# Graph neural network message passing over sorted and unsorted edges

A Trainium2 kernel in Tile, and a series of changes to it. Each change is traced through the code, then its result is given.

The kernel sorts edges by target window into 37 tiles of 128 slots. `on_cells` takes this sorted path when `cells_i` allows it, and otherwise runs `run_blocks` over unsorted edges. The edge update of layer 2 runs in `over_pairs`: each `For_i` trip handles `PG` = 7 window pairs in eight rounds of eleven steps, with a new pair in `hidden`, `activate` and `output` beside an old pair in `features` and `to_targets`. A pair has ten chunks of up to four blocks of 128 columns; SP prefetches their features into `ft` tiles, PE accumulates in PSUM banks tagged `po`, ScalarE applies Silu and copies, and VectorE builds the one-hot rows and adds residuals. `manual_schedule` lists PE, DVE, Activation and SP, so these keep code order, while semaphores and slot releases order the data between engines.

## The inputs

The reference program's inputs, by name, type and shape:

~~~text
x: float32 [12500, 16]
src: int32 [412500]
dst: int32 [412500]
edge_attr_8: float32 [412500, 8]
edge_weight: float32 [412500]
node_vec1: float32 [12500, 1]
L0_gnn_W_msg_tp: float32 [16, 8, 16]
L0_gnn_W_msg_lin: float32 [16, 16]
L0_gnn_W_upd_tp: float32 [16, 16, 16]
L0_gnn_W_upd_lin: float32 [16, 16]
L1_gnn_weight_matrix: float32 [8, 16, 16]
L1_gnn_bias: float32 [16]
L2_gnn_node_enc_w0: float32 [16, 64]
L2_gnn_node_enc_b0: float32 [64]
L2_gnn_node_enc_w1: float32 [64, 64]
L2_gnn_node_enc_b1: float32 [64]
L2_gnn_node_enc_g: float32 [64]
L2_gnn_node_enc_beta: float32 [64]
L2_gnn_edge_enc_w0: float32 [8, 64]
L2_gnn_edge_enc_b0: float32 [64]
L2_gnn_edge_enc_w1: float32 [64, 64]
L2_gnn_edge_enc_b1: float32 [64]
L2_gnn_edge_enc_g: float32 [64]
L2_gnn_edge_enc_beta: float32 [64]
L2_gnn_edge_blk_w0: float32 [2, 192, 64]
L2_gnn_edge_blk_b0: float32 [2, 64]
L2_gnn_edge_blk_w1: float32 [2, 64, 64]
L2_gnn_edge_blk_b1: float32 [2, 64]
L2_gnn_edge_blk_g: float32 [2, 64]
L2_gnn_edge_blk_beta: float32 [2, 64]
L2_gnn_node_blk_w0: float32 [2, 128, 64]
L2_gnn_node_blk_b0: float32 [2, 64]
L2_gnn_node_blk_w1: float32 [2, 64, 64]
L2_gnn_node_blk_b1: float32 [2, 64]
L2_gnn_node_blk_g: float32 [2, 64]
L2_gnn_node_blk_beta: float32 [2, 64]
L2_gnn_dec_w0: float32 [64, 64]
L2_gnn_dec_b0: float32 [64]
L2_gnn_dec_w1: float32 [64, 16]
L2_gnn_dec_b1: float32 [16]
L3_gnn_W1: float32 [32, 16]
L3_gnn_b1: float32 [32]
L3_gnn_W2: float32 [16, 32]
L3_gnn_b2: float32 [16]
~~~

## The kernel

This version passes the check below. Parts that the changes do not touch are left out, as marked.

~~~python
import math
from contextlib import ExitStack, contextmanager
import concourse.bass as bass
import concourse.tile as tile
from concourse import bass_isa, mybir
from concourse.bass import ds
from concourse.bass_types import dram_disjoint_views
from concourse.masks import make_identity
from concourse._compat import with_exitstack
F32 = mybir.dt.float32
BF16 = mybir.dt.bfloat16
I32 = mybir.dt.int32
U8 = mybir.dt.uint8
AF = mybir.ActivationFunctionType
ALU = mybir.AluOpType
AX = mybir.AxisListType
P = 128
TS = 16
BLK = P * TS
REP = 4
EPS = 1e-5
CELLS = 128
CAP = 32
TC = CELLS * CAP // P
TO = 5
TT = TC + TO
TL = 35
WORDS = 16
W_EW, W_ONE, W_LS, W_LD, W_SRC, W_DST = 8, 9, 10, 11, 12, 13
NONE = 255.0
GROUPS = [(0, 8), (8, 8), (16, 8), (24, 8), (32, TO)]
CHUNKS = [(t, min(4, TT - t)) for t in range(0, TT, 4)]
PG = 7
SG = 49
PARTS = [(0, 16), (16, 16), (32, TO)]
LAG = 5
CG = 14
MAGIC = 12582912.0
RSQRT_SEED = 0x5F3759DF
@with_exitstack
def tile_gnn(ctx: ExitStack, tc: tile.TileContext, a: dict, out: bass.AP):
    nc = tc.nc
    v, sc, pe, gp, sp = nc.vector, nc.scalar, nc.tensor, nc.gpsimd, nc.sync
    NP = a["x"].shape[0]
    C = NP // P
    NB = a["src"].shape[0] // BLK
    ND = NP // P
    E = a["edges"]
    RM = TT * P
    assert C * CELLS == NP and ND % CG == 0 and ND % SG == 0
    consts = ctx.enter_context(tc.tile_pool(name="consts", bufs=1))
    keep = ctx.enter_context(tc.tile_pool(name="keep", bufs=1))
    dram = ctx.enter_context(tc.tile_pool(name="dram", bufs=1, space=bass.MemoryType.DRAM))
    @contextmanager
    def banks(**bufs):
        with tc.tile_pool(name="psum", bufs=1, space=bass.MemoryType.PSUM) as pool:
# ... lines 57 to 60 left out
    def bank(tag):
        pool, bufs = now[0]
        return pool.tile([P, 512], F32, name=tag, bufs=bufs[tag])
    ident = consts.tile([P, P], F32, name="ident")
    make_identity(nc, ident)
    iota_row = consts.tile([P, P], F32, name="iota_row")
    gp.iota(iota_row, pattern=[[1, P]], base=0, channel_multiplier=0,
            allow_small_or_imprecise_dtypes=True)
    spare_row = consts.tile([P, 1], F32, name="spare_row")
    gp.iota(spare_row, pattern=[[0, 1]], base=NP, channel_multiplier=1,
            allow_small_or_imprecise_dtypes=True)
    earlier = consts.tile([P, P], F32, name="earlier")
# ... lines 73 to 75 left out
    iota_bf = consts.tile([P, P], BF16, name="iota_bf")
    v.tensor_copy(iota_bf, iota_row)
    iota_col = consts.tile([P, 1], F32, name="iota_col")
    gp.iota(iota_col, pattern=[[0, 1]], base=0, channel_multiplier=1, allow_small_or_imprecise_dtypes=True)
    minus_col = consts.tile([P, 1], F32, name="minus_col")
    v.tensor_scalar(minus_col, iota_col, -1.0, None, op0=ALU.mult)
    one_col = consts.tile([P, 1], F32, name="one_col")
    v.memset(one_col, 1.0)
    ones_r = consts.tile([P, P], BF16, name="ones_r")
    v.memset(ones_r, 0.0)
    v.memset(ones_r[0:3, :], 1.0)
    sel16 = consts.tile([P, 16], F32, name="sel16")
# ... lines 88 to 90 left out
    ones3 = consts.tile([3, P], BF16, name="ones3")
    v.memset(ones3, 1.0)
    def row_bc(src, n, parts=P):
        return bass.AP(tensor=src.tensor, offset=src.offset, ap=[[0, parts], [1, n]])
    def load_w(name, src, rows, cols):
        t = consts.tile([rows, cols], F32, name=name)
        sp.dma_start(t, src)
        return t
    def load_b(name, src, n):
        t = consts.tile([P, n], F32, name=name)
        sp.dma_start(t, row_bc(src, n))
        return t
    def center(t, n):
        m = consts.tile([t.shape[0], 1], F32, name="row_mean", bufs=2)
# ... lines 105 to 107 left out
    def pair_diag(name, src, centered):
        d = consts.tile([P, P], F32, name=name)
        two = consts.tile([P, 64], F32, name=name + "_2")
        v.memset(d, 0.0)
        sp.dma_start(two[0:64, :], src)
        sp.dma_start(two[64:128, :], src)
        if centered:
            center(two, 64)
        v.tensor_copy(d[0:64, 0:64], two[0:64, :])
        v.tensor_copy(d[64:128, 64:128], two[64:128, :])
        return d
    def bias_rows(name, src, centered):
        b = consts.tile([3, 64], F32, name=name + "_f")
        sp.dma_start(b, row_bc(src, 64, 3))
        if centered:
            center(b, 64)
        part = consts.tile([3, 3, 64], BF16, name=name + "_p")
        back = consts.tile([3, 64], F32, name=name + "_b")
        acc = consts.tile([3, 64], F32, name=name + "_a")
        for k in range(3):
            v.tensor_copy(part[:, k, :], b)
            v.tensor_copy(back, part[:, k, :])
            v.tensor_sub(b, b, back)
            if k == 0:
                v.tensor_scalar(acc, back, ident[0:3, 0:1], None, op0=ALU.mult)
            else:
                v.scalar_tensor_tensor(acc, back, ident[0:3, k:k + 1], acc, op0=ALU.mult, op1=ALU.add)
        r = consts.tile([P, 8, 64], BF16, name=name)
        v.memset(r, 0.0)
        v.tensor_copy(r[0:3], acc[:, None, :].to_broadcast([3, 8, 64]))
        return r.rearrange("p t f -> p (t f)")
    def rsqrt(y, s, n, pool, scale, eps):
        t = pool.tile([P, n], F32, name="rs_t")
# ... lines 141 to 144 left out
        for _ in range(3):
            v.tensor_mul(t, y, y)
            v.tensor_mul(t, t, s)
            v.scalar_tensor_tensor(y, t, 1.5, y, op0=ALU.add, op1=ALU.mult)
    def bc_last(t, n):
        return t[:, :, None].to_broadcast([t.shape[0], t.shape[1], n])
    def bc_mid(t, m):
        return t[:, None, :].to_broadcast([t.shape[0], m, t.shape[1]])
    wmsg = load_w("wmsg", a["L0_gnn_W_msg_tp"].rearrange("i j h -> i (j h)"), 16, 128)
    v.tensor_scalar(wmsg, wmsg, 1.0 / math.sqrt(16 * 8), None, op0=ALU.mult)
    wmsg_hj = consts.tile([16, 128], F32, name="wmsg_hj")
# ... lines 156 to 163 left out
    w1c = consts.tile([P, 16], F32, name="w1c")
# ... lines 165 to 176 left out
    ee_w0 = consts.tile([P, 8, 64], F32, name="ee_w0")
# ... lines 178 to 181 left out
    ec_w0 = consts.tile([P, 8, 64], F32, name="ec_w0")
# ... lines 183 to 186 left out
    ec_w0 = ec_w0.rearrange("p t f -> p (t f)")
    ee_b0 = bias_rows("ee_b0", a[p2 + "edge_enc_b0"], False)
    ee_w1 = pair_diag("ee_w1", a[p2 + "edge_enc_w1"], True)
    ee_b1 = bias_rows("ee_b1", a[p2 + "edge_enc_b1"], True)
    ee_g = load_b("ee_g", a[p2 + "edge_enc_g"], 64)
    ee_be = load_b("ee_be", a[p2 + "edge_enc_beta"], 64)
    def twice(name, src):
        t = consts.tile([P, 1], F32, name=name)
# ... lines 195 to 200 left out
    for s in range(2):
        w0, f = a[p2 + "edge_blk_w0"][s], {}
        f["w0e"] = pair_diag(f"eb_w0e{s}", w0[0:64, :], False)
        f["w0sd"] = consts.tile([64, 128], F32, name=f"eb_w0sd{s}")
        sp.dma_start(f["w0sd"][:, 0:64], w0[64:128, :])
        sp.dma_start(f["w0sd"][:, 64:128], w0[128:192, :])
        f["b0"] = load_b(f"eb_b0{s}", a[p2 + "edge_blk_b0"][s], 64)
        f["w1"] = pair_diag(f"eb_w1{s}", a[p2 + "edge_blk_w1"][s], True)
        f["w1x"] = consts.tile([P, P], F32, name=f"eb_w1x{s}")
        v.memset(f["w1x"], 0.0)
        sp.dma_start(f["w1x"][0:64, 64:128], f["w1"][64:128, 64:128])
        sp.dma_start(f["w1x"][64:128, 0:64], f["w1"][0:64, 0:64])
        f["b1"] = bias_rows(f"eb_b1{s}", a[p2 + "edge_blk_b1"][s], True)
        f["g"] = load_b(f"eb_g{s}", a[p2 + "edge_blk_g"][s], 64)
        f["be"] = load_b(f"eb_be{s}", a[p2 + "edge_blk_beta"][s], 64)
# ... lines 216 to 219 left out
        f["b0"] = load_b(f"nb_b0{s}", a[p2 + "node_blk_b0"][s], 64)
        f["w1"] = load_w(f"nb_w1{s}", a[p2 + "node_blk_w1"][s], 64, 64)
        center(f["w1"], 64)
        f["b1"] = load_b(f"nb_b1{s}", a[p2 + "node_blk_b1"][s], 64)
        center(f["b1"], 64)
        f["g"] = load_b(f"nb_g{s}", a[p2 + "node_blk_g"][s], 64)
        f["be"] = load_b(f"nb_be{s}", a[p2 + "node_blk_beta"][s], 64)
        nb.append(f)
    eb[0]["sum_be"], eb[1]["sum_be"] = consts.tile([P, 64], F32, name="sum_be"), eb[1]["be"]
    v.tensor_add(eb[0]["sum_be"], eb[0]["be"], ee_be)
    be0 = twice("eb_be2", a[p2 + "edge_blk_beta"][0])
    be_w0e = consts.tile([P, 64], F32, name="be_w0e")
    with banks(**usual):
        pb0 = bank("pa")
        pe.matmul(pb0[:, 0:64], lhsT=be0[0:64, :].to_broadcast([64, P]), rhs=eb[1]["w0e"][0:64, 0:64], start=True,
# ... lines 235 to 244 left out
    t_msg = dram.tile([NP, 128], F32, name="t_msg")
    t_l1 = dram.tile([NP, 128], F32, name="t_l1")
    t_src = [dram.tile([NP, 64], F32, name=f"t_src{s}") for s in range(2)]
    t_dst = [dram.tile([NP, 64], F32, name=f"t_dst{s}") for s in range(2)]
    t_gc = [dram.tile([NP, 16], F32, name=f"t_gc{s}") for s in range(2)]
    g_l0 = [dram.tile([NP + P, 16], F32, name=f"g_l0{r}") for r in range(REP)]
    g_l1 = dram.tile([NP + P, 17], F32, name="g_l1")
    g_l2 = [dram.tile([NP + P, 64], F32, name=f"g_l2{s}") for s in range(2)]
    g_gc = [dram.tile([NP + P, 16], F32, name=f"g_gc{s}") for s in range(2)]
    e_keep = dram.tile([NB, P, TS * 64], F32, name="e_keep")
    cells = nc.dram_tensor("cells", [ND * RM + SG * TL * P, WORDS], F32).ap()
    t_h = dram.tile([NP, 16], F32, name="t_h")
    g_e = dram.tile([NP, 64], F32, name="g_e")
    e_feat = [dram.tile([ND // 2, P, TT * P], F32, name=f"e_feat{s}") for s in range(2)]
    t_node = dram.tile([NP, 64], F32, name="t_node")
    slot_lo = nc.dram_tensor("slot_lo", [ND, 2 * TT * P], U8).ap()
    t_acc = dram.tile([NP, 16], F32, name="t_acc")
    m_over = dram.tile([ND, P, TO * 16], F32, name="m_over")
    def rows(t):
        return t[0:NP, :].rearrange("(p c) d -> p c d", c=C)
    X = keep.tile([P, C, 16], F32, name="X")
    H = keep.tile([P, C, 16], F32, name="H")
    DIS = keep.tile([P, C], F32, name="DIS")
    sp.dma_start(X, a["x"].rearrange("(p c) d -> p c d", c=C))
    with tc.tile_pool(name="prep", bufs=1) as wk:
        zero = wk.tile([P, (C + 1) * 64], F32, name="zero")
# ... lines 271 to 273 left out
    cells_i = keep.tile([1, 1], I32, name="cells_i")
    est_i = keep.tile([1, P], I32, name="est_i")
    tall = keep.tile([P, 2], F32, name="tall")
    deg = keep.tile([P, ND], F32, name="deg")
    cur = keep.tile([P, 1], F32, name="cur")
    def window_starts(wk):
        n = NB * TS
        di = wk.tile([P, n], I32, name="ws_di")
        sp.dma_start(di, a["dst"].rearrange("(p j) -> p j", p=P))
        v.tensor_single_scalar(di, di, 7, op=ALU.arith_shift_right)
        df = wk.tile([P, n], F32, name="ws_df")
        v.tensor_copy(df, di)
        est = wk.tile([P, P], F32, name="ws_est")
        part = wk.tile([P, P], F32, name="ws_part")
        hit = wk.tile([P, n], F32, name="ws_hit")
        at = wk.tile([P, 4], F32, name="ws_at")
        num = wk.tile([P, 4], F32, name="ws_num")
# ... lines 291 to 297 left out
        every = wk.tile([P, P], F32, name="ws_every")
# ... lines 299 to 304 left out
    def sort_edges():
        with tc.tile_pool(name="ws", bufs=1) as wk:
            window_starts(wk)
        with tc.tile_pool(name="so1", bufs=1) as one, tc.tile_pool(name="so", bufs=2) as ed, \
                banks(acc=4, po=1, pc=1, pl=2):
            k = {}
            k["empty"] = one.tile([P, TT, WORDS], F32, name="empty")
            v.memset(k["empty"], 0.0)
            v.memset(k["empty"][:, :, W_LS:W_LD + 1], NONE)
            k["tri"] = one.tile([P, P], BF16, name="tri")
# ... lines 315 to 317 left out
            k["ones_bf"] = one.tile([P, P], BF16, name="ones_bf")
            v.memset(k["ones_bf"], 1.0)
            k["ones_f"] = one.tile([P, P], F32, name="ones_f")
            v.memset(k["ones_f"], 1.0)
            k["before"] = one.tile([P, TL, TL], F32, name="before")
# ... lines 323 to 325 left out
            k["dump"] = one.tile([P, TL], F32, name="dump")
# ... lines 327 to 330 left out
            nought = one.tile([P, 512], BF16, name="nought")
# ... lines 332 to 337 left out
            k["parted"] = [one.tile([P, TC, 4, 16], F32, name=f"parted{b}") for b in range(2)]
# ... lines 339 to 402 left out
            ok = one.tile([1, 1], F32, name="ok")
            v.tensor_scalar(ok, tall[0:1, 0:1], float(E), None, op0=ALU.is_equal)
            v.scalar_tensor_tensor(cells_i, tall[0:1, 1:2], float(TO * P), ok, op0=ALU.is_le, op1=ALU.mult)
            got = ed.tile([C, CELLS, 16], F32, name="wide", bufs=1)
# ... lines 407 to 412 left out
    class Window:
# ... lines 414 to 416 left out
        def small(self, name, n=TL, dtype=F32, bufs=None):
            return self.ed.tile([P, n], dtype, name=name, bufs=bufs)
        def own_rows(self):
            return self.cells[ds(self.d * RM, RM), :].rearrange("(p t) w -> p (t w)", t=TT)
        def load(self):
            sp.dma_start(self.own_rows(), self.k["empty"].rearrange("p t w -> p (t w)"))
            self.rec = self.ed.tile([P, TL, WORDS], F32, name="rec", bufs=4)
            at = sp.value_load(est_i[0:1, ds(self.d, 1)], min_val=0, max_val=NB * BLK)
            sp.dma_start(self.rec.rearrange("p t w -> p (t w)"),
                         a["rec"][ds(at, TL * P), :].rearrange("(p t) w -> p (t w)", t=TL))
        def keys(self):
# ... lines 428 to 437 left out
            S = small("s_S")
# ... lines 439 to 444 left out
        def hot_cells(self):
            self.ohs = self.ed.tile([P, TL, P], BF16, name="s_ohs", bufs=2)
# ... lines 447 to 454 left out
        def look_up(self):
# ... lines 456 to 469 left out
            both, hit = small("s_both"), ed.tile([P, TT, P], F32, name="wide", bufs=1)[:, 0:TL, :]
            v.tensor_tensor(hit, ohs, bc_mid(base, TL), ALU.mult)
            v.tensor_reduce(both, hit, AX.X, ALU.add)
            eq = ed.tile([P, TL, TL], F32, name="s_eq", bufs=1)
# ... lines 474 to 519 left out
        def read_back(self):
            self.c = self.ed.tile([P, TT, WORDS], F32, name="c0", bufs=4)
            sp.dma_start(self.c.rearrange("p t w -> p (t w)"), self.own_rows())
        def slot_rows(self):
# ... lines 524 to 526 left out
            u = self.ed.tile([TT, 2, P], U8, name="sr_u")
            sc.copy(u.rearrange("t k p -> t (k p)"), pt[:TT, 0:2 * P])
            sc.dma_start(self.slots[ds(self.d, 1), :].rearrange("o (k t p) -> (o t) k p", k=2, p=P), u)
        def load_rows(self):
            self.u = self.ed.tile([P, TT * P], U8, name="u0")
            sp.dma_start(self.u, self.slots[ds(self.d, 1), TT * P:].to_broadcast([P, TT * P]))
            self.win = self.ed.tile([P, P], F32, name="win0")
            sp.dma_start(self.win, t_msg[ds(self.d * P, P), :])
        def hot_rows(self):
            self.hots, self.got = [], {}
            for t0, k in PARTS:
                hot = self.ed.tile([P, 16 * P], F32, name="hot_dt0", bufs=3)
                v.tensor_scalar(hot[:, :k * P], self.u[:, t0 * P:(t0 + k) * P], iota_col, None, op0=ALU.is_equal)
                self.hots.append(hot)
# ... lines 541 to 548 left out
        def products(self, *chunks):
            for i in chunks:
                if i == 0:
                    self.prod = self.ed.tile([P, TT, P], F32, name="wide", bufs=1)
# ... lines 553 to 556 left out
        def hot_sources(self):
            self.hot = self.ed.tile([P, TC, C], F32, name="hot_s0", bufs=1)
            v.tensor_tensor(self.hot, bc_mid(self.k["pc"][:, 0:C], TC), bc_last(self.c[:, 0:TC, W_LS], C),
                            ALU.is_equal)
        def message(self, i):
            t0, k = PARTS[i]
            pre = self.ed.tile([P, 16, 16], F32, name="pre0")
# ... lines 564 to 568 left out
            else:
                m = self.ed.tile([P, TO * 16], F32, name="m0")
# ... lines 571 to 578 left out
    def node_linear(src, win, w, wout, wk, take):
        k0 = min(4, 512 // wout)
        for c in range(0, C, k0):
# ... lines 582 to 585 left out
            st = wk.tile([P, 512], F32, name="st", bufs=2)
# ... lines 587 to 591 left out
            take(c, k, po[:, :k * wout].rearrange("p (k o) -> p k o", k=k))
    def biased(dst, b, then=None):
        def take(c, k, ps):
            v.tensor_tensor(dst[:, c:c + k, :], ps, bc_mid(b, k), ALU.add)
# ... lines 596 to 598 left out
    def plain(dst):
        return lambda c, k, ps: v.tensor_copy(dst[:, c:c + k, :], ps)
    def relu_ln(dst, src, wk):
        s = wk.tile([P, C], F32, name="ln_s")
        y = wk.tile([P, C], F32, name="ln_y")
        q = wk.tile([P, C, 16], F32, name="ln_q")
# ... lines 605 to 612 left out
    def affine_ln(y, g, be, wk, q):
        s = wk.tile([P, C], F32, name="al_s")
        r = wk.tile([P, C], F32, name="al_r")
# ... lines 616 to 621 left out
    class Adding:
        def __init__(self, tables, idx, vals, n, w, ed, first=0):
            self.tables, self.idx, self.vals, self.n, self.w, self.ed, self.first = tables, idx, vals, n, w, ed, first
        def compare(self):
            n, ed = self.n, self.ed
            key = self.key = ed.tile([P, n], F32, name="key")
            v.tensor_copy(key, self.idx)
            same = self.same = ed.tile([P, n, P], F32, name="same")
# ... lines 630 to 636 left out
        def rows(self):
            n, ed, key = self.n, self.ed, self.key
            low = ed.tile([P, n, P], F32, name="low", bufs=1)
            v.tensor_tensor(low, self.same, bc_mid(earlier, n), ALU.mult)
            dup = ed.tile([P, n], F32, name="dup")
            v.tensor_reduce(dup, low, AX.X, ALU.add)
            off = ed.tile([P, n], F32, name="off")
            v.tensor_scalar(off, key, -1.0, spare_row, op0=ALU.mult, op1=ALU.add)
            v.scalar_tensor_tensor(off, dup, 0.0, off, op0=ALU.is_gt, op1=ALU.mult)
            self.row = ed.tile([P, n], I32, name="row")
            v.tensor_tensor(self.row, key, off, ALU.add)
        def sums(self):
            n, w = self.n, self.w
            self.summed = self.ed.tile([P, n, w], F32, name="summed")
# ... lines 651 to 674 left out
    def run_blocks(body):
        with tc.tile_pool(name="ed", bufs=2) as ed:
            with tc.For_i(0, NB, 1) as i:
                body(Block(i, ed))
    class Block:
        def __init__(self, at, ed):
            self.at, self.ed = at, ed
        def tile(self, name, shape, dtype=F32, bufs=None):
            return self.ed.tile([P, *shape], dtype, name=name, bufs=bufs)
        def load(self, name, view, shape, dtype=F32):
            t = self.tile(name, shape, dtype)
            sp.dma_start(t, view[:, ds(self.at, 1), :].rearrange("p b t -> p (b t)"))
            return t
        def gather(self, name, table, idx, w):
            g = self.tile(name, [TS, w])
# ... lines 690 to 697 left out
        def contract(self, pre, ea, rows_of):
            for q in range(TS // 4):
                prod = self.tile("prod", [32, 16])
# ... lines 701 to 703 left out
        def pairs_to_features(self, name, x):
            xt = self.tile(name, [8, P], bufs=1)
# ... lines 706 to 723 left out
        def norm(self, banks, g):
            y = self.tile("ny", [TS, 64], bufs=2)
            s = self.tile("ns", [TS])
            r = self.tile("nr", [TS])
# ... lines 728 to 737 left out
    def l0_block(b):
        ea = b.load("ea", ea_v, [TS * 8])
        srci = b.load("srci", src_v, [TS], I32)
        pre = b.tile("pre", [TS, 16])
# ... lines 742 to 747 left out
    def l1_block(b):
        ea = b.load("ea", ea_v, [TS * 8])
        g = b.gather("g128", t_l1, b.load("srci", src_v, [TS], I32), 128)
        msg = b.tile("msg", [TS, 17])
# ... lines 752 to 756 left out
    def l2_block(s):
        def body(b):
            f = eb[s]
            from_src = b.gather("gs", t_src[s], b.load("srci", src_v, [TS], I32), 64)
            from_dst = b.gather("gd", t_dst[s], b.load("dstj", dst_v, [TS], I32), 64)
            e = b.tile("e", [TS, 64])
            if s == 0:
                ea = b.load("ea", ea_v, [TS * 8])
                pt = bank("pt")
                pe.transpose(pt[:, 0:P], ea, ident)
                eat = b.tile("eat", [P])
                sc.copy(eat, pt[:, 0:P])
                hid = b.tile("hid", [TS, 64])
                for hf in range(2):
                    k = slice(64 * hf, 64 * hf + 64)
                    po = bank("po")
                    pe.matmul(po, lhsT=ones3, rhs=ee_b0[0:3, :], start=True, stop=False, skip_group_check=True)
                    pe.matmul(po, lhsT=eat[k, :], rhs=ee_w0[k, :], start=False, stop=True, skip_group_check=True)
                    sc.activation(hid[:, 8 * hf:8 * hf + 8, :].rearrange("p t f -> p (t f)"), po, AF.Silu)
                y = b.norm(b.linear(b.pairs_to_features("ht", hid), ee_w1, ee_b1), ee_g)
                v.tensor_tensor(e, y, bc_mid(ee_be, TS), ALU.add)
            else:
                sp.dma_start(e.rearrange("p t f -> p (t f)"),
                             e_keep[ds(b.at, 1), :, :].rearrange("b p f -> (b p) f"))
            et = b.pairs_to_features("et", e)
            hid = b.tile("hid", [TS, 64])
            for hf in range(2):
                o = slice(8 * hf, 8 * hf + 8)
                po = bank("po")
                for j in range(4):
                    pe.matmul(po[:, j * P:(j + 1) * P], lhsT=et[:, 4 * hf + j, :], rhs=f["w0e"], start=j == 0,
                              stop=j == 3, skip_group_check=True)
                v.tensor_tensor(hid[:, o, :], po.rearrange("p (t f) -> p t f", t=8), from_src[:, o, :], ALU.add)
                v.tensor_tensor(hid[:, o, :], hid[:, o, :], from_dst[:, o, :], ALU.add)
                sc.activation(hid[:, o, :], hid[:, o, :], AF.Silu)
            y = b.norm(b.linear(b.pairs_to_features("ht", hid), f["w1"], f["b1"]), f["g"])
            v.tensor_tensor(y, y, bc_mid(f["be"], TS), ALU.add)
            v.tensor_tensor(e, e, y, ALU.add)
            if s == 0:
                sp.dma_start(e_keep[ds(b.at, 1), :, :].rearrange("b p f -> (b p) f"),
                             e.rearrange("p t f -> p (t f)"))
            b.scatter_dst(g_l2[s], e, 64)
        return body
    def l3_block(s):
        def body(b):
            g = b.gather("g16", t_gc[s], b.load("srci", src_v, [TS], I32), 16)
            ew = b.load("ew", ew_v, [TS])
            msg = b.tile("gmsg", [TS, 16])
            v.tensor_tensor(msg, g, bc_last(ew, 16), ALU.mult)
            b.scatter_dst(g_gc[s], msg, 16)
        return body
    def table128(w, table, wk):
        def take(c, k, ps):
            t = wk.tile([P, 4, 128], F32, name="t128", bufs=3)
# ... lines 811 to 813 left out
    def l1_table():
        with tc.tile_pool(name="n1t", bufs=1) as wk:
            table128(w1t, t_l1, wk)
    def on_cells(stage, body, first=None):
        fits = nc.values_load(cells_i[0:1, 0:1], min_val=0, max_val=1)
        with tc.If(fits > 0) as fork:
            stage()
        with fork.Else():
            if first is not None:
                first()
            run_blocks(body)
    def beyond(out, table, c):
        for t in range(TO):
            gp.indirect_dma_start(out=out[:, t, :], out_offset=None, in_=table,
                                  in_offset=bass.IndirectOffsetOnAxis(
                                      ap=c[:, TC + t, W_SRC:W_SRC + 1].bitcast(I32), axis=0))
    def cell_rows(d):
        return cells[ds(d * RM, RM), :].rearrange("(p t) w -> p (t w)", t=TT)
    def table(one, t, w):
        tab = one.tile([C, CELLS, w], F32, name="tab")
        sp.dma_start(tab, t.rearrange("(s q) f -> q s f", q=C))
        return tab
    class Summed:
        by_dve = ()
        def __init__(self, d, ed):
            self.d, self.ed, self.hs, self.vals, self.hd = d, ed, {}, {}, {}
        def load(self):
            self.c = self.ed.tile([P, TT, WORDS], F32, name="c", bufs=3)
            sp.dma_start(self.c.rearrange("p t w -> p (t w)"), cell_rows(self.d))
            self.u = self.ed.tile([C, TC * P], U8, name="places")
            sp.dma_start(self.u, slot_lo[ds(self.d, 1), 0:TC * P].to_broadcast([C, TC * P]))
        def fetch(self):
            self.xo = self.ed.tile([P, TO, 16], F32, name="xo")
            beyond(self.xo, self.source, self.c)
        def hot_sources(self, i):
# ... lines 849 to 852 left out
            o = self.hs[i] = self.ed.tile([C, 8 * P], F32, name="hot_s", bufs=3)
            if i in self.by_dve:
                v.tensor_scalar(o, u, iota_col[:C, :], None, op0=ALU.is_equal)
            else:
                off = self.ed.tile([C, 8 * P], BF16, name="off")
# ... lines 858 to 871 left out
        def hot_targets(self, i):
            t0, k = GROUPS[i]
            o = self.hd[i] = self.ed.tile([P, 8, P], F32, name="hot_d", bufs=3)
            v.tensor_tensor(o[:, :k, :], bc_mid(iota_row, k), bc_last(self.c[:, t0:t0 + k, W_LD], P), ALU.is_equal)
    def over_windows(make):
        et = mybir.EngineType
        n = len(GROUPS)
        with tc.tile_pool(name="cw", bufs=2) as ed:
            with tc.For_i(0, ND, CG) as i, tc.manual_schedule(engines={et.PE, et.DVE, et.Activation, et.SP}):
                ws = [make(i + g, ed) for g in range(CG)]
                def at(k):
                    return [(ws[k // n], k % n)] if 0 <= k < CG * n else []
                ws[0].load()
                ws[0].fetch()
                for k in range(-2, CG * n + 5):
                    if k >= 0 and k % n == 0 and k // n + 1 < CG:
                        ws[k // n + 1].load()
                    if k % n == 3 and 0 < k // n + 1 < CG:
                        ws[k // n + 1].fetch()
                    for w, g in at(k + 2):
                        w.hot_sources(g)
                    for w, g in at(k + 1):
                        w.gather(g)
                    for w, g in at(k - 1):
                        w.add(g)
                    for w, g in at(k):
                        w.values(g)
                        w.hot_targets(g)
                    for w, g in at(k - n):
                        w.end(g)
    def l1_cells():
        class Messages(Summed):
            source = t_h
            def values(self, i):
                t0, k = GROUPS[i]
                prod = self.vals[i] = self.ed.tile([P, 8, 130], F32, name="prod1", bufs=3)
# ... lines 908 to 918 left out
            def end(self, k):
                ed = self.ed
                if k == 1:
                    self.got = ed.tile([P, 130], F32, name="got1")
                    sc.copy(self.got, self.acc[:, 0:130])
                    self.sum = ed.tile([P, 17], F32, name="add1")
# ... lines 925 to 929 left out
                elif k == 3:
                    self.turned = ed.tile([P, P], F32, name="gt1")
# ... lines 932 to 937 left out
        with tc.tile_pool(name="l1t", bufs=1) as one:
            Messages.tab = table(one, t_h, 16)
            over_windows(Messages)
    def flat(t):
        return t.rearrange("p t f -> p (t f)")
    class Pair:
# ... lines 944 to 947 left out
        def load(self):
            ed = self.ed
            self.c = ed.tile([P, 2, TT, WORDS], F32, name="c2", bufs=1)
            sp.dma_start(self.c.rearrange("p d t w -> p d (t w)"),
                         cells[ds(self.m * (2 * RM), 2 * RM), :].rearrange("(d p t) w -> p d (t w)", d=2, t=TT))
        def places(self, which, t0, t1, name, bufs):
            n = C if which == 0 else P
            u = self.ed.tile([n, 2, (t1 - t0) * P], U8, name=name, bufs=bufs)
            o = which * TT * P
            sp.dma_start(u, slot_lo[ds(self.m * 2, 2), o + t0 * P:o + t1 * P][None, :, :].to_broadcast(
                [n, 2, (t1 - t0) * P]))
            return u
        def start(self):
            self.lod = self.ed.tile([P, 2, TT], F32, name="lod", bufs=3)
            sc.copy(self.lod, self.c[:, :, :, W_LD])
            self.sums = self.ed.tile([P, 2 * TT], F32, name="nsum")
        def blocks(self, c):
            return 4 if c < 9 else TO - 4
        def silu(self, po, c):
            n = self.blocks(c) * P
            self.hid = self.ed.tile([P, 4 * P], F32, name="hidn", bufs=3)
            sc.activation(self.hid[:, :n], po[:, :n], AF.Silu)
        def outs(self, c, w1, b1):
            k, po, hid = self.blocks(c), bank("po"), self.hid
            n = k * P
            pe.matmul(po[:, :n], lhsT=ones_r, rhs=b1[:, :n], start=True, stop=False, skip_group_check=True)
            for j in range(k):
                pe.matmul(po[:, j * P:(j + 1) * P], lhsT=hid[:, j * P:(j + 1) * P], rhs=w1, start=False,
                          stop=j == k - 1, skip_group_check=True)
            sq = self.ed.tile([P, 8, 64], F32, name="sq")
            sc.activation(flat(sq)[:, :n], po[:, :n], AF.Square)
            self.ys[c] = self.ed.tile([P, 4, P], F32, name="y", bufs=12)
            sc.copy(flat(self.ys[c])[:, :n], po[:, :n])
            return lambda: v.tensor_reduce(self.sums[:, 8 * c:8 * c + 2 * k], sq[:, :2 * k, :], AX.X, ALU.add)
        def normed(self):
            self.r = self.ed.tile([P, 2 * TT], F32, name="nr")
            rsqrt(self.r, self.sums, 2 * TT, self.ed, 1.0 / 64, EPS)
        def scale(self, c):
# ... lines 986 to 988 left out
            hot = self.hot[c] = self.ed.tile([P, 2, 4, P], F32, name="hot2")
# ... lines 990 to 1004 left out
        def row(self, s, c):
            o = 4 * c * P
            return e_feat[s][ds(self.m, 1), :, o:o + self.blocks(c) * P].rearrange("o p f -> (o p) f")
# ... lines 1008 to 1020 left out
        def total(self, g2):
            self.got = self.ed.tile([P, P], F32, name="got2")
            sc.activation(self.got, self.acc[:, 0:P], AF.Copy, scale=g2)
        def finish(self, be, before, after):
# ... lines 1025 to 1027 left out
            add = ed.tile([P, 2, 64], F32, name="add2")
            sums = pt[:, 0:P].rearrange("p (d f) -> p d f", d=2)
            if before is None:
                v.tensor_copy(add, sums)
            else:
                v.tensor_tensor(add, sums, self.old, ALU.add)
            for w in range(2 if be is not None else 0):
                v.scalar_tensor_tensor(add[:, w, :], be, deg[:, ds(self.m * 2 + w, 1)], add[:, w, :], op0=ALU.mult,
                                       op1=ALU.add)
            sp.dma_start(after[ds(self.m * (2 * P), 2 * P), :].rearrange("(d p) f -> p d f", d=2), add)
        def load_sums(self, t):
            self.old = self.ed.tile([P, 2, 64], F32, name="old2", bufs=3)
            sp.dma_start(self.old, t[ds(self.m * (2 * P), 2 * P), :].rearrange("(d p) f -> p d f", d=2))
    def over_pairs(make):
        et = mybir.EngineType
        with tc.tile_pool(name="cp", bufs=2) as ed:
            with tc.For_i(0, ND // 2, PG) as i, tc.manual_schedule(engines={et.PE, et.DVE, et.Activation, et.SP}):
# ... lines 1045 to 1047 left out
                for c in range(4):
                    ws[0].load_features(c)
                ended = None
                for g in range(PG + 1):
                    new, old = (ws[g] if g < PG else None), (ws[g - 1] if g else None)
                    then = ws[g + 1] if g + 1 < PG else None
                    if new:
                        new.start()
                        new.hot_rows(0)
                    for c in range(11):
                        if new and c < 6:
                            new.load_features(c + 4)
                        elif then and 6 < c:
                            then.load_features(c - 7)
                        if then and c == 5:
                            then.load()
                        if then and c == 7:
                            then.load_more()
                        if new and c < 9:
                            new.hot_rows(c + 1)
                        if new and c < 10:
                            new.hidden(c)
                        if old:
                            if c == 0:
# ... lines 1072 to 1074 left out
                            if c:
                                old.features(c - 1)
                        if new and c:
                            reduce = new.output(c - 1)
                        if new and c < 10:
                            new.activate(c)
                        if old and c:
                            old.to_targets(c - 1)
                        if new and c:
# ... lines 1084 to 1093 left out
    class Encoded(Pair):
        gain = ee_g2
        def load_more(self):
            self.over = self.ed.tile([P, 2, TO, 16], F32, name="over")
            sp.dma_start(self.over.rearrange("p d t f -> p d (t f)"),
                         m_over[ds(self.m * 2, 2), :, :].rearrange("d p f -> p d f"))
        def load_features(self, c):
            pass
        def start(self):
            Pair.start(self)
            self.idx = self.ed.tile([P, 2, TO], I32, name="idx")
            v.tensor_copy(self.idx, self.c[:, :, TC:, W_SRC].bitcast(I32))
            self.eat = {0: self.words(0)}
        def words(self, part):
# ... lines 1108 to 1114 left out
            eat = self.ed.tile([P, 4, P], F32, name="eatt", bufs=3)
            sc.copy(eat[:n, :2 * k, :].rearrange("p k s -> p (k s)"), pt[:n, :2 * k * P])
            return eat
        def hot_rows(self, c):
            if c == 2:
                self.eat[1] = self.words(1)
            if c == 6:
                self.eat[2] = self.words(2)
        def hidden(self, c):
            self.po = po = bank("po")
            if c < 8:
                by = po.rearrange("p (w t s) -> p w t s", w=2, t=2)
                for t in range(2):
                    o = (2 * c + t) % 8 * 64
                    for h in range(2):
                        pe.matmul(by[64 * h:64 * h + 64, :, t, :], lhsT=ec_w0[:, o:o + 64],
                                  rhs=self.eat[c // 4][:, 2 * h:2 * h + 2, :], start=True, stop=True, skip_group_check=True)
            else:
                n = TO * WORDS
                for j in range(self.blocks(c)):
                    o = 4 * (c - 8) + j
                    for w in range(2):
                        pe.matmul(po[64 * w:64 * w + 64, j * P:(j + 1) * P], lhsT=ec_w0[:n, o * 64:(o + 1) * 64],
                                  rhs=self.eat[2][:n, w, :], start=True, stop=True, skip_group_check=True)
        def activate(self, c):
            self.silu(self.po, c)
        def output(self, c):
            return self.outs(c, ee_w1, ee_b1)
        def features(self, c):
            n = self.blocks(c) * P
            ft = self.ed.tile([P, 4 * P], F32, name="ft", bufs=3)
            sc.activation(ft[:, :n], self.turn(c)[:, :n], AF.Identity, bias=ee_be2, scale=ee_g2)
            sp.dma_start(self.row(0, c), ft[:, :n])
# ... lines 1148 to 1160 left out
    def encode_cells():
        over_pairs(Encoded)
    def l2_cells(s):
        f = eb[s]
        class Updated(Pair):
            gain = f["g2"]
            tab = None
            def load_more(self):
                ed = self.ed
                self.us = self.places(0, 0, TC, "us2", 1)
                self.ud = self.places(1, 0, TC, "ud2", 1)
                self.uo = self.places(1, TC, TT, "uo2", 2)
                self.td = td = ed.tile([P, 2, 64], F32, name="td")
                sp.dma_start(td, t_dst[s][ds(self.m * (2 * P), 2 * P), :].rearrange("(d p) f -> p d f", d=2))
                self.load_sums(g_e if s == 0 else g_l2[0])
                self.xo = ed.tile([P, 2, TO, 64], F32, name="xo2", bufs=2)
                for w in range(2):
                    for t in range(TO):
                        gp.indirect_dma_start(out=self.xo[:, w, t, :], out_offset=None, in_=t_src[s],
                                              in_offset=bass.IndirectOffsetOnAxis(
                                                  ap=self.c[:, w, TC + t, W_SRC:W_SRC + 1].bitcast(I32), axis=0))
            def load_features(self, c):
                n = self.blocks(c) * P
                self.ft[c] = ft = self.ed.tile([P, 4 * P], F32, name="ft", bufs=17 if s == 0 else 7)
                sp.dma_start(ft[:, :n], self.row(s, c))
            def start(self):
                Pair.start(self)
                if s == 1:
                    v.tensor_tensor(self.td, self.td, bc_mid(be_w0e, 2), ALU.add)
                self.hd, self.hs = {}, {}
            def hot_rows(self, c):
                ed = self.ed
                hd = self.hd[c] = ed.tile([P, 2, 2, 2 * P], F32, name="hot_dt")
                if c < 8:
                    def of(u):
                        return u.rearrange("n w (h x) -> n w h x", h=2)[:, :, :, 2 * c * P:2 * (c + 1) * P]
                    hs = self.hs[c] = ed.tile([C, 2, 2, 2 * P], F32, name="hot_st")
                    v.tensor_scalar(hd, of(self.ud), iota_col, None, op0=ALU.is_equal)
                    v.tensor_scalar(hs, of(self.us), iota_col[:C, :], None, op0=ALU.is_equal)
                else:
                    o, n = (c - 8) * 4 * P, self.blocks(c) * P
                    v.tensor_scalar(hd.rearrange("p w h x -> p w (h x)")[:, :, :n], self.uo[:, :, o:o + n], iota_col, None,
                                    op0=ALU.is_equal)
            def hidden(self, c):
                n = self.blocks(c) * P
                if c % 2 == 0:
                    self.pos = [bank("po") for _ in range(2)]
                    for half in range(2):
                        for e in range(2):
                            h, m = (half + e) % 2, self.blocks(c + e) * P
                            x = slice(64 * h, 64 * h + 64)
                            pe.matmul(self.pos[e][64 * half:64 * half + 64, :m], lhsT=f["w0e"][x, x],
                                      rhs=self.ft[c + e][x, :m], start=True, stop=False, skip_group_check=True)
                self.po = po = self.pos[c % 2]
                hd = self.hd[c]
                def half(h, out, lhsT, rhs, start=False, stop=False):
                    o = 64 * ((h + c) % 2)
                    pe.matmul(out[o:o + 64], lhsT=lhsT, rhs=rhs, start=start, stop=stop, skip_group_check=True)
                if c < 8:
                    hs = self.hs[c]
                    by = po.rearrange("p (w t s) -> p w t s", w=2, t=2)
                    for w in range(2):
                        for h in range(2):
                            half(h, po[:, 2 * w * P:2 * (w + 1) * P], self.td[:, w, :], hd[:, w, h, :])
                    for t in range(2):
                        for q in range(4):
                            o = t * P + CAP * q
                            for h in range(2):
                                half(h, by[:, :, t, CAP * q:CAP * (q + 1)], self.tab[:, TC * q + 16 * h + 2 * c + t, :],
                                     hs[:, :, h, o:o + CAP], stop=True)
                else:
                    hd = hd.rearrange("p w h x -> p w (h x)")
                    for w in range(2):
                        half(w, po[:, :n], self.td[:, w, :], hd[:, w, :n])
                    for j in range(self.blocks(c)):
                        for w in range(2):
                            half(w, po[:, j * P:(j + 1) * P], self.xo[:, w, 4 * (c - 8) + j, :], ident, stop=True)
            def activate(self, c):
                self.silu(self.po, c)
            def output(self, c):
                return self.outs(c, f["w1x"] if c % 2 else f["w1"], f["b1"])
            def features(self, c):
                if s == 0:
                    n = self.blocks(c) * P
                    ft = self.ft[c]
                    v.scalar_tensor_tensor(ft[:, :n], self.turn(c)[:, :n], f["g2"], ft[:, :n], op0=ALU.mult, op1=ALU.add)
                    sp.dma_start(self.row(1, c), ft[:, :n])
            def also(self, c):
                pass
            def end(self):
                self.finish(f["sum_be"], True, g_l2[s])
        def stage():
            with tc.tile_pool(name="l2t", bufs=1) as one:
                Updated.tab = table(one, t_src[s], 64)
                over_pairs(Updated)
        return stage
    def l3_cells(s):
        class Weighted(Summed):
            source = t_gc[s]
            by_dve = (0,)
            def values(self, i):
                t0, k = GROUPS[i]
                x = self.vals[i] = self.ed.tile([P, 9, 16], F32, name="xw", bufs=3)
# ... lines 1264 to 1274 left out
            def end(self, k):
                if k == 1:
                    self.four = self.ed.tile([P, P], F32, name="four")
# ... lines 1278 to 1281 left out
                elif k == 3:
                    sums = self.ed.tile([P, 16], F32, name="add3")
                    sc.copy(sums, self.pb[:, 0:16])
                    sp.dma_start(g_gc[s][ds(self.d * P, P), :], sums)
        def stage():
            with tc.tile_pool(name="l3t", bufs=1) as one:
# ... lines 1288 to 1290 left out
    with tc.tile_pool(name="n0", bufs=1) as wk:
# ... lines 1292 to 1296 left out
    def l0_table():
        with tc.tile_pool(name="n0t", bufs=1) as wk:
            table128(wmsg, t_msg, wk)
    on_cells(encode_cells, l0_block, l0_table)
    with tc.tile_pool(name="n1", bufs=1) as wk:
        acc = wk.tile([P, C, 16], F32, name="acc")
        sp.dma_start(acc, rows(g_l0[0]))
        for r in range(1, REP):
            more = wk.tile([P, C, 16], F32, name="more", bufs=2)
            sp.dma_start(more, rows(g_l0[r]))
            v.tensor_add(acc, acc, more)
        more = wk.tile([P, C, 16], F32, name="more", bufs=2)
        sp.dma_start(more, rows(t_acc))
        v.tensor_add(acc, acc, more)
        agg = wk.tile([P, C, 16], F32, name="agg")
        node_linear(acc, 16, wml, 16, wk, plain(agg))
        u = wk.tile([P, C, 16], F32, name="u")
        def bilinear(c, k, ps):
            prod = wk.tile([P, 2, 16, 16], F32, name="uprod", bufs=2)
# ... lines 1316 to 1321 left out
        u2 = wk.tile([P, C, 16], F32, name="u2")
# ... lines 1323 to 1328 left out
    def tables_l2(s, node, wk):
        f = eb[s]
        def take(c, k, ps):
            t = wk.tile([P, 2, 4, 64], F32, name="t64", bufs=3)
# ... lines 1333 to 1337 left out
    with tc.tile_pool(name="n2", bufs=1) as wk:
        agg = wk.tile([P, C, 17], F32, name="agg1")
        sp.dma_start(agg, rows(g_l1))
        msg = wk.tile([P, C, 16], F32, name="msg1")
# ... lines 1342 to 1344 left out
        wdeg = wk.tile([P, C], F32, name="wdeg")
        v.tensor_scalar(wdeg, agg[:, :, 16], 1.0, None, op0=ALU.add)
        some = wk.tile([P, C], F32, name="some")
# ... lines 1348 to 1352 left out
        hid = wk.tile([P, C, 64], F32, name="hid2")
        node = wk.tile([P, C, 64], F32, name="node")
# ... lines 1355 to 1360 left out
    def node_update(s, wk):
        f = nb[s]
        hid = wk.tile([P, C, 64], F32, name="hid")
        with tc.tile_pool(name="nu", bufs=1) as one:
            NA = one.tile([P, C, 128], F32, name="NA")
# ... lines 1366 to 1368 left out
        y = wk.tile([P, C, 64], F32, name="y3")
        node_linear(hid, 64, f["w1"], 64, wk, biased(y, f["b1"]))
        affine_ln(y, f["g"], f["be"], wk, hid)
        node = wk.tile([P, C, 64], F32, name="node")
# ... lines 1373 to 1375 left out
    with tc.tile_pool(name="n3", bufs=1) as wk:
# ... lines 1377 to 1380 left out
    with tc.tile_pool(name="n4", bufs=1) as wk:
        node = node_update(1, wk)
        hid = wk.tile([P, C, 64], F32, name="hid")
        d = wk.tile([P, C, 16], F32, name="dec")
# ... lines 1385 to 1391 left out
    def received(s, wk):
        m = wk.tile([P, C, 16], F32, name="recv")
# ... lines 1394 to 1397 left out
    with tc.tile_pool(name="n5", bufs=1) as wk:
        m = received(0, wk)
        h32 = wk.tile([P, C, 32], F32, name="h32")
# ... lines 1401 to 1406 left out
    with tc.tile_pool(name="n6", bufs=1) as wk:
# ... lines 1408 to 1411 left out
def kernel(**inputs):
# ... lines 1413 to 1415 left out
    def arr(x):
        return np.ascontiguousarray(np.asarray(x))
# ... lines 1418 to 1420 left out
    def pad(x, rows, fill=0):
# ... lines 1422 to 1424 left out
        return full
    def records(src, dst, ea, ew, e_pad, none):
        r = np.zeros((e_pad + TL * P, WORDS), np.float32)
        k = r.view(np.int32)
        k[:, W_SRC] = k[:, W_DST] = none
        m = arr(src).shape[0]
        r[:m, 0:8], r[:m, W_EW], r[:m, W_ONE] = arr(ea), arr(ew), 1.0
        k[:m, W_SRC], k[:m, W_DST] = arr(src), arr(dst)
        return r
# ... lines 1434 to 1449 left out
    for name, x in given.items():
        arrays[f"in_{name}"] = x
        aps[name] = nc.dram_tensor(f"in_{name}", x.shape, mybir.dt.from_np(x.dtype), kind="ExternalInput").ap()
    aps["edges"] = e
    out = nc.dram_tensor("out_0", (n_pad, 16), F32, kind="ExternalOutput").ap()
# ... lines 1455 to 1459 left out
~~~

## The check

Each version is built for the chip and then run in the instruction-level simulator with its race detector on. The run must end, and the outputs must be finite and agree with the reference within bounds. A version can fail by a data race (a PSUM bank conflict among them), a semaphore race, a deadlock, NaN or inf, wrong values, a read of memory that it has not written, or a refusal by the build. The simulator fills memory that was never written with NaN and refuses most reads of bytes that still belong to an earlier tile. Tile gives a tile its slot at its first write; tiles of one tag take their slots in the order in which the code first writes them, while other ready work may be reordered; a deadlock over slots is found when the kernel is built.

## Change 1, to the kernel above

~~~diff
--- before.py
+++ after.py
@@ -206,10 +206,6 @@
         sp.dma_start(f["w0sd"][:, 64:128], w0[128:192, :])
         f["b0"] = load_b(f"eb_b0{s}", a[p2 + "edge_blk_b0"][s], 64)
         f["w1"] = pair_diag(f"eb_w1{s}", a[p2 + "edge_blk_w1"][s], True)
-        f["w1x"] = consts.tile([P, P], F32, name=f"eb_w1x{s}")
-        v.memset(f["w1x"], 0.0)
-        sp.dma_start(f["w1x"][0:64, 64:128], f["w1"][64:128, 64:128])
-        sp.dma_start(f["w1x"][64:128, 0:64], f["w1"][0:64, 0:64])
         f["b1"] = bias_rows(f"eb_b1{s}", a[p2 + "edge_blk_b1"][s], True)
         f["g"] = load_b(f"eb_g{s}", a[p2 + "edge_blk_g"][s], 64)
         f["be"] = load_b(f"eb_be{s}", a[p2 + "edge_blk_beta"][s], 64)
@@ -1045,7 +1041,7 @@
                 ws = [make(i + g, ed) for g in range(PG)]
                 ws[0].load()
                 ws[0].load_more()
-                for c in range(4):
+                for c in range(3):
                     ws[0].load_features(c)
                 ended = None
                 for g in range(PG + 1):
@@ -1055,10 +1051,10 @@
                         new.start()
                         new.hot_rows(0)
                     for c in range(11):
-                        if new and c < 6:
-                            new.load_features(c + 4)
-                        elif then and 6 < c:
-                            then.load_features(c - 7)
+                        if new and c < 7:
+                            new.load_features(c + 3)
+                        elif then and c >= 8:
+                            then.load_features(c - 8)
                         if then and c == 5:
                             then.load()
                         if then and c == 7:
@@ -1181,7 +1177,7 @@
                                                   ap=self.c[:, w, TC + t, W_SRC:W_SRC + 1].bitcast(I32), axis=0))
             def load_features(self, c):
                 n = self.blocks(c) * P
-                self.ft[c] = ft = self.ed.tile([P, 4 * P], F32, name="ft", bufs=17 if s == 0 else 7)
+                self.ft[c] = ft = self.ed.tile([P, 4 * P], F32, name="ft", bufs=15 if s == 0 else 6)
                 sp.dma_start(ft[:, :n], self.row(s, c))
             def start(self):
                 Pair.start(self)
@@ -1203,19 +1199,12 @@
                                     op0=ALU.is_equal)
             def hidden(self, c):
                 n = self.blocks(c) * P
-                if c % 2 == 0:
-                    self.pos = [bank("po") for _ in range(2)]
-                    for half in range(2):
-                        for e in range(2):
-                            h, m = (half + e) % 2, self.blocks(c + e) * P
-                            x = slice(64 * h, 64 * h + 64)
-                            pe.matmul(self.pos[e][64 * half:64 * half + 64, :m], lhsT=f["w0e"][x, x],
-                                      rhs=self.ft[c + e][x, :m], start=True, stop=False, skip_group_check=True)
-                self.po = po = self.pos[c % 2]
+                self.po = po = bank("po")
                 hd = self.hd[c]
                 def half(h, out, lhsT, rhs, start=False, stop=False):
-                    o = 64 * ((h + c) % 2)
-                    pe.matmul(out[o:o + 64], lhsT=lhsT, rhs=rhs, start=start, stop=stop, skip_group_check=True)
+                    pe.matmul(out[64 * h:64 * h + 64], lhsT=lhsT, rhs=rhs, start=start, stop=stop, skip_group_check=True)
+                for h in range(2):
+                    half(h, po[:, :n], f["w0e"][:, 64 * h:64 * h + 64], self.ft[c][:, :n], start=True)
                 if c < 8:
                     hs = self.hs[c]
                     by = po.rearrange("p (w t s) -> p w t s", w=2, t=2)
@@ -1238,7 +1227,7 @@
             def activate(self, c):
                 self.silu(self.po, c)
             def output(self, c):
-                return self.outs(c, f["w1x"] if c % 2 else f["w1"], f["b1"])
+                return self.outs(c, f["w1"], f["b1"])
             def features(self, c):
                 if s == 0:
                     n = self.blocks(c) * P
~~~

The change drops `w1x`, computes `hidden` one chunk at a time with a fixed half order instead of in alternating pairs, prefetches three feature chunks instead of four, and gives `ft` 15 or 6 buffers. Two things are to be checked: whether every `ft` load finds a slot whose last reader comes earlier, and whether each half of `po` matches the layout that `f["w1"]` expects in `outs`.

For `s == 0` the last reader of `ft[c]` is `sp.dma_start(self.row(1, c), ft[:, :n])`, at step `c + 1` of the next round. Before the load at step `c` = 1 to 6 the new pair holds `c + 3` tiles and the old pair `11 - c`, which is 14; the load makes 15. With the load counted, the sum is 14 at `c = 0`, and at `c` = 8 to 10 it is 10 + (11 - c) + (c - 7) = 14. The store freeing old chunk `c - 2` stands one step earlier on SP, so 15 slots suffice. For `s == 1`, `hidden(c)` reads last and chunks `c` to `c + 3` need 4 of 6.

`hidden` writes half `h` to `out[64 * h:64 * h + 64]` for every `c`. The 64 columns of `w0e` from `64 * h` are zero in the other half's rows, so each half sees its own features. `f["w1"]` is block-diagonal and keeps half `h` in the 64 columns from `64 * h`. The Trainium skill's page "PSUM — Partial Sum Buffer" limits a group's clear to the quadrants written, so the second `start=True` leaves half 0 intact.

Verdict: it passes the check.

Result: the version passed the check.

## Change 2, to the kernel above

~~~diff
--- before.py
+++ after.py
@@ -1055,10 +1055,10 @@
                         new.start()
                         new.hot_rows(0)
                     for c in range(11):
-                        if new and c < 6:
-                            new.load_features(c + 4)
-                        elif then and 6 < c:
-                            then.load_features(c - 7)
+                        if new and c < 7:
+                            new.load_features(c + 3)
+                        elif then and c >= 8:
+                            then.load_features(c - 8)
                         if then and c == 5:
                             then.load()
                         if then and c == 7:
~~~

The change shortens the feature prefetch inside the loop of `over_pairs` to three chunks ahead, leaving the four initial loads for `ws[0]` as they are. Two things are to be checked: whether `hidden` at each even `c` finds both `self.ft[c]` and `self.ft[c + 1]` already loaded, and whether the `ft` slots stay obtainable when `ws[0]` loads chunk 3 twice.

At step `c` the load of chunk `c + 3` stands before `new.hidden(c)`. Every later pair receives chunks 0 to 2 at `c` = 8 to 10 of the round before and chunks 3 to 9 at `c` = 0 to 6 of its own; `ws[0]` receives 0 to 3 before the loop. `hidden(0)` therefore finds chunks 0 and 1, and `hidden(8)` finds chunks 8 and 9, loaded at steps 5 and 6. At each even `c`, `c + 1` is below `c + 3`, so both operands are there.

For `ws[0]`, step 0 loads chunk 3 into a new tile and rebinds `self.ft[3]`; both loads read the same `self.row(s, 3)`. The first tile has only its own DMA as accessor, so its release needs no later instruction. With `s == 0` the live tiles peak at `c + 4` new plus `11 - c` old, which is 15; even counting the unread one gives 16 of 17. With `s == 1`, even steps hold at most four tiles, chunks `c` to `c + 3` up to `c = 6`, and 4 plus 1 is 5 of 7. No load waits for a reader behind it.

Verdict: it passes the check.

Result: the version passed the check.

## Change 3, on top of change 1

~~~diff
--- before.py
+++ after.py
@@ -1041,7 +1041,7 @@
                 ws = [make(i + g, ed) for g in range(PG)]
                 ws[0].load()
                 ws[0].load_more()
-                for c in range(3):
+                for c in range(4):
                     ws[0].load_features(c)
                 ended = None
                 for g in range(PG + 1):
~~~

The change has `over_pairs` load four feature chunks of `ws[0]` before its loop instead of three, while the loop still loads chunk `c + 3` at step `c`. Two things are to be checked: whether the first tile stored in `ft[3]`, which is then replaced, gives its slot back, and whether 15 or 6 `ft` buffers cover all tiles live at once.

Before the loop `ws[0].load_features(3)` fills a tile and binds it to `self.ft[3]`. At `g = 0`, `c = 0`, `new.load_features(c + 3)` fills another tile from the same `self.row(s, 3)` and rebinds the entry, so `hidden(3)` and `features(3)` read the second. The first tile has one accessor, the DMA that writes it. Its release depends on that DMA alone, and the slot returns without any later SP instruction.

With `s == 0`, first writes number 4 before the loop, 7 at `c` = 0 to 6, 3 at `c` = 8 to 10, and 2 at `g = 1`, `c` = 0 and 1: 16 in all. At the sixteenth, ten tiles of `ws[0]` and five of `ws[1]` are live, exactly 15, and the replaced tile's slot serves it. From `c = 2` each load finds at most 14 held, since the store of old chunk `c - 2` stands one step earlier on SP. With `s == 1`, `hidden(c)` reads last: chunks `c` to `c + 3` plus the replaced tile are 5 of 6.

Verdict: it passes the check.

Result: the version passed the check.

## Change 4, to the kernel above

~~~diff
--- before.py
+++ after.py
@@ -1181,7 +1181,7 @@
                                                   ap=self.c[:, w, TC + t, W_SRC:W_SRC + 1].bitcast(I32), axis=0))
             def load_features(self, c):
                 n = self.blocks(c) * P
-                self.ft[c] = ft = self.ed.tile([P, 4 * P], F32, name="ft", bufs=17 if s == 0 else 7)
+                self.ft[c] = ft = self.ed.tile([P, 4 * P], F32, name="ft", bufs=15 if s == 0 else 6)
                 sp.dma_start(ft[:, :n], self.row(s, c))
             def start(self):
                 Pair.start(self)
@@ -1238,7 +1238,7 @@
             def activate(self, c):
                 self.silu(self.po, c)
             def output(self, c):
-                return self.outs(c, f["w1x"] if c % 2 else f["w1"], f["b1"])
+                return self.outs(c, f["w1"], f["b1"])
             def features(self, c):
                 if s == 0:
                     n = self.blocks(c) * P
~~~

The change reduces the `ft` buffers from 17 or 7 to 15 or 6 and passes `f["w1"]` to `outs` for every chunk. Two things are to be checked: whether the half order that `hidden` writes for odd `c` agrees with `f["w1"]` and the later use of `ys`, and whether the `ft` buffers cover the four-chunk prefetch with the chunks `features` still needs.

For odd `c`, `hidden` writes at `o = 64 * ((h + c) % 2)`, and its `w0e` matmul swaps through `h = (half + e) % 2`, so half 0 lies in partitions 64 to 127. `f["w1x"]` put the halves back; block-diagonal `f["w1"]` leaves the columns of `ys` swapped, and `features` adds them to the wrong rows of `ft`. That fault corrupts values only in execution, whereas slots are settled at build, so the slots are met first.

For `s == 0` a tile's last reader is `sp.dma_start(self.row(1, c), ft[:, :n])`, in the pair's next round. Round `g = 0` writes 4 + 6 tiles for `ws[0]` and, at `c` = 7 to 10, 4 for `ws[1]`; `g = 1`, `c = 0` writes the fifteenth. No `features` has yet been issued.

At `c = 1`, `new.load_features(c + 4)` needs a sixteenth. The earliest release is `ws[0]`'s `ft[0]`, which waits for the store in `old.features(0)`. That store follows the load in code, and `manual_schedule` lists `et.SP`. The load waits for the slot, the slot for the store, and the store for the load.

Verdict: it deadlocks.

Result: the version deadlocked.

~~~text
DeadlockException: Deadlock detected!
Tile ft_29725 (needed by I-29726, InstDMACopy from kernel.py::1185) is waiting for a slot of tag 'ft' (without tag= or offset=, a tile's tag is its name) of pool 'cp' (bufs=15); all of that tag's slots are held by ft_29224, ft_29226, ft_29228, ft_29230, ft_29239, ft_29273, ft_29312, ft_29357, ft_29396, ft_29441, ft_29525, ft_29603, ft_29636, ft_29655, ft_29672.
If the tiles on a line above must be live at the same time, raise bufs= for their tag or give some of them another tag.
  line 1455, in kernel: with tile.TileContext(nc) as tc:
~~~
